# A change to a kernel

A Trainium2 kernel in Tile for eight cores. Each change is traced through the code before it is run; then its result is given, and at the end why.

## The inputs

From the reference program:

~~~python
kernel_name = 'mk_adj_ffn_d1_adj_r2_0c1cb7'
~~~

The reference program's inputs, by name, type and shape, before any split over the cores:

~~~text
x: bfloat16 [8192, 128]
adj: bfloat16 [8192, 8192]
L0_gnn_W: bfloat16 [128, 128]
L0_ffn_W_fx: bfloat16 [512, 128]
L0_ffn_b_fx: bfloat16 [512]
L0_ffn_W_x: bfloat16 [512, 128]
L0_ffn_b_x: bfloat16 [512]
L0_ffn_W_slice: bfloat16 [64, 64]
L0_ffn_b_slice: bfloat16 [64]
L0_ffn_temperature: bfloat16 [1, 8, 1, 1]
L0_ffn_hy_in_w: bfloat16 [1168, 512]
L0_ffn_hy_conv_w: bfloat16 [640, 3]
L0_ffn_hy_conv_b: bfloat16 [640]
L0_ffn_hy_dt_bias: bfloat16 [8]
L0_ffn_hy_A_log: bfloat16 [8]
L0_ffn_hy_D: bfloat16 [8]
L0_ffn_hy_fcD_w: bfloat16 [8, 512]
L0_ffn_hy_norm_w: bfloat16 [512]
L0_ffn_hy_out_w: bfloat16 [512, 512]
L0_ffn_out_w: bfloat16 [128, 512]
L0_ffn_out_b: bfloat16 [128]
~~~

## The kernel

This version passes the check below.

~~~python
import numpy as np
import concourse.bass as bass
import concourse.tile as tile
from concourse import mybir
B = mybir.dt.bfloat16
F = mybir.dt.float32
U = mybir.dt.uint32
ACT = mybir.ActivationFunctionType
ALU = mybir.AluOpType
AX = mybir.AxisListType
GROUPS = [list(range(8))]
def input_shard_spec():
    rows = ("core_a", "core_b", "hbm")
    return {"x": (rows, None), "adj": (rows, None)}
def _consts():
    p = np.arange(128)
    ident = np.eye(128)
    e4 = (p[:, None] % 32 == np.arange(32)[None, :])
    half = p // 64
    r = p % 64
    same = half[:, None] == half[None, :]
    fw = half == 0
    lm = same & np.where(fw[:, None], r[:, None] > r[None, :], r[:, None] < r[None, :])
    t = np.arange(64)
    rm = np.where(fw[:, None], r[:, None] <= t[None, :] - 1, r[:, None] >= t[None, :] + 1)
    id2 = r[:, None] == t[None, :]
    sel = np.zeros((128, 128))
    sel[0] = 1
    sel[32] = 1
    parts = [ident, e4, lm, rm, same, id2, sel]
    offs, o = [], 0
    for a in parts:
        offs.append((o, o + a.shape[1]))
        o += a.shape[1]
    return np.concatenate([a.astype(np.float32) for a in parts], axis=1), offs
def kernel(tc, ins, outs):
    nc = tc.nc
    w = {k[7:] if k.startswith("L0_ffn_") else k: v for k, v in ins.items()}
    x, adj, out = ins["x"], ins["adj"], outs[0]
    cnp, offs = _consts()
    NCON = cnp.shape[1]
    ctab = nc.inline_tensor(np.ascontiguousarray(cnp))
    KB = 1024
    with (
        tc.sbuf_pool(name="const", bufs=1) as cp,
        tc.sbuf_pool(name="keep", bufs=1) as kp,
        tc.sbuf_pool(name="big", bufs=1) as bigp,
        tc.sbuf_pool(name="stg", bufs=5) as stg,
        tc.psum_pool(name="psy", bufs=1) as psy,
        tc.psum_pool(name="psw", bufs=4) as psw,
        tc.psum_pool(name="psd", bufs=1) as psd,
    ):
        nc.scalar.preload_act_table_set("natural_log_exp_and_others")
        Sall = [kp.tile([128, 8, 128], B, name=f"Sall{t}") for t in range(8)]
        Urecv = kp.tile([128, 8, 264], B, name="Urecv")
        AT = [bigp.tile([128, 32, 128], U, name=f"AT{t}", offset=16 * KB * t) for t in range(8)]
        adjv = adj.rearrange("(q p t) (R s c) -> t q s p R c", q=4, p=32, t=8, R=8, s=4)
        stages = {}
        def issue(g):
            t, q = g // 4, g % 4
            st = stg.tile([128, 2048], B, name="st")
            stages[g] = st
            for s in range(4):
                pool = s == 3 or (s == 1 and q == 0)
                eng = nc.gpsimd if pool else nc.sync
                eng.dma_start(out=st[32 * s:32 * s + 32, :].rearrange("p (R c) -> p R c", R=8), in_=adjv[t, q, s])
        xo = kp.tile([128, 8, 128], B, name="xo")
        nc.scalar.dma_start(out=xo[:], in_=x.rearrange("(p t) d -> p t d", t=8))
        con = cp.tile([128, NCON], F, name="con")
        nc.scalar.dma_start(out=con[:], in_=ctab[:, :])
        for g in range(4):
            issue(g)
        conb = cp.tile([128, NCON], B, name="conb")
        def cf(i):
            return con[:, offs[i][0]:offs[i][1]]
        def cb(i):
            return conb[:, offs[i][0]:offs[i][1]]
        identb, e4f, lmf, rmf, rmb = cb(0), cf(1), cf(2), cf(3), cb(3)
        samef, id2f, selb = cf(4), cf(5), cb(6)
        onesb = cp.tile([128, 128], B, name="onesb")
        nc.vector.memset(onesb[:], 1.0)
        onesf = cp.tile([128, 1], F, name="onesf")
        nc.vector.memset(onesf[:], 1.0)
        o32 = cp.tile([128, 1], F, name="o32")
        nc.vector.memset(o32[:], 1.0 / 32)
        r512 = cp.tile([128, 1], B, name="r512")
        nc.vector.memset(r512[:], 1.0 / 512)
        epsb = cp.tile([128, 1], F, name="epsb")
        nc.vector.memset(epsb[:], 1e-5)
        cm = tc.collective(replica_groups=GROUPS, shared_outs=[s[:] for s in Sall] + [Urecv[:]], sems=9)
        cc = cm.__enter__()
        mv1 = kp.tile([128, 8, 2], F, name="mv1")
        for t in range(8):
            bs = cp.tile([128, 6], F, name="bs", bufs=2)
            nc.vector.bn_stats(bs[:], xo[:, t, :])
            nc.vector.bn_aggr(mv1[:, t, :], bs[:])
        nc.vector.tensor_copy(conb[:], con[:])
        negid = cp.tile([128, 128], B, name="negid")
        nc.vector.tensor_scalar(out=negid[:], in0=cf(0), scalar1=-1.0, scalar2=None, op0=ALU.mult)
        lr1 = kp.tile([128, 8], F, name="lr1")
        nc.scalar.activation(lr1[:], mv1[:, :, 1], ACT.Ln, bias=epsb[:])
        nc.vector.tensor_scalar(out=lr1[:], in0=lr1[:], scalar1=-0.5, scalar2=None, op0=ALU.mult)
        def load(name, shape, ap, eng=None):
            tl = cp.tile(shape, B, name=name)
            (eng or nc.gpsimd).dma_start(out=tl[:], in_=ap)
            return tl
        W = {}
        def row(ap, n):
            return ap.rearrange("(o c) -> o c", o=1)
        loads = [
            ("Wn", [128, 128], ins["L0_gnn_W"][:, :]),
            ("wx", [128, 4, 128], w["W_x"].rearrange("(k p) d -> p k d", p=128)),
            ("ws2", [64, 2, 64], w["W_slice"][:, :].unsqueeze(1).to_broadcast([64, 2, 64])),
            ("tmpb", [128, 8], w["temperature"].rearrange("a h b c -> (a b) (h c)").to_broadcast([128, 8])),
            ("bxc", [128, 4], w["b_x"].rearrange("(k p) -> p k", p=128)),
            ("bsl", [1, 2, 64], row(w["b_slice"], 64).unsqueeze(1).to_broadcast([1, 2, 64])),
            ("wfx", [128, 4, 128], w["W_fx"].rearrange("(k p) d -> p k d", p=128)),
            ("bfx", [128, 512], row(w["b_fx"], 512).to_broadcast([128, 512])),
            ("obr", [128, 128], row(w["out_b"], 128).to_broadcast([128, 128])),
            ("ow", [128, 512], w["out_w"][:, :]),
            ("fcn", [8, 512], w["hy_fcD_w"][:, :]),
            ("nwb", [128, 4], w["hy_norm_w"].rearrange("(k p) -> p k", p=128)),
            ("cwx", [128, 4, 3], w["hy_conv_w"][0:512, :].rearrange("(k p) t -> p k t", p=128)),
            ("cwy", [64, 2, 3], w["hy_conv_w"][512:640, :].rearrange("(k p) t -> p k t", p=64)),
            ("convb", [1, 640], row(w["hy_conv_b"], 640)),
            ("dtb", [1, 8], row(w["hy_dt_bias"], 8)),
            ("drow", [1, 8], row(w["hy_D"], 8)),
            ("alog", [128, 8], row(w["hy_A_log"], 8).to_broadcast([128, 8])),
        ]
        def emit_loads(n):
            for _ in range(n):
                if loads:
                    nm, shp, ap = loads.pop(0)
                    W[nm] = load(nm, shp, ap)
        WT = cp.tile([128, 128], B, name="WT")
        Wl = cp.tile([128, 8, 64], B, name="Wl")
        bcr = cp.tile([128, 512], B, name="bcr")
        WfxT = cp.tile([128, 4, 128], B, name="WfxT")
        owbd = cp.tile([128, 4, 2, 128], B, name="owbd")
        wsbd = cp.tile([128, 2, 64], B, name="wsbd")
        rtemp = cp.tile([128, 8], F, name="rtemp")
        fc8 = cp.tile([128, 4, 8], B, name="fc8")
        nwf = cp.tile([128, 4], F, name="nwf")
        cwf = cp.tile([128, 6, 3], F, name="cwf")
        drep = cp.tile([1, 8, 64], B, name="drep")
        Arow = cp.tile([128, 8], F, name="Arow")
        dia = cp.tile([128, 6, 3, 128], B, name="dia")
        def prep_f():
            for k in range(6):
                pn = 128 if k < 4 else 64
                nc.gpsimd.tensor_tensor(out=dia[0:pn, k, :, 0:pn], in0=identb[0:pn, 0:pn].unsqueeze(1).to_broadcast([pn, 3, pn]),
                                        in1=cwf[0:pn, k, :].unsqueeze(2).to_broadcast([pn, 3, pn]), op=ALU.mult)
        def prep_a():
            pw = psw.tile([128, 1024], B, name="pw", tag="w")
            nc.tensor.transpose(pw[:, 0:128], W["Wn"][:], identb)
            nc.tensor.transpose(pw[:, 128:192], W["ws2"][:].rearrange("p a b -> p (a b)"), identb[0:64, 0:64])
            nc.scalar.copy(WT[:], pw[:, 0:128])
            nc.gpsimd.memset(wsbd[:], 0.0)
            for a in range(2):
                nc.scalar.copy(wsbd[64 * a:64 * a + 64, a, :], pw[64 * a:64 * a + 64, 128:192])
            nc.vector.tensor_scalar(out=rtemp[:], in0=W["tmpb"][:], scalar1=1e-6, scalar2=None, op0=ALU.max)
            nc.vector.reciprocal(rtemp[:], rtemp[:])
        def prep_b():
            wsf = wsbd[:].rearrange("p a g -> p (a g)")
            pwl = psw.tile([128, 512], F, name="pwl", tag="w")
            for j in range(4):
                nc.tensor.matmul(pwl[:, 128 * j:128 * j + 128], W["wx"][:, j, :], wsf, start=True, stop=True, skip_group_check=True)
            nc.vector.tensor_tensor(out=Wl[:], in0=pwl[:].rearrange("p (h g) -> p h g", h=8), in1=rtemp[:].unsqueeze(2).to_broadcast([128, 8, 64]), op=ALU.mult)
        def prep_c():
            wsf = wsbd[:].rearrange("p a g -> p (a g)")
            pbc = psw.tile([128, 512], F, name="pbc", tag="w")
            for j in range(4):
                nc.tensor.matmul(pbc[0:1, 128 * j:128 * j + 128], W["bxc"][:, j:j + 1], wsf, start=True, stop=False, skip_group_check=True)
                nc.tensor.matmul(pbc[0:1, 128 * j:128 * j + 128], onesb[0:1, 0:1], W["bsl"][:].rearrange("p a g -> p (a g)"), start=False, stop=True, skip_group_check=True)
            bcf = cp.tile([1, 8, 64], F, name="bcf")
            nc.vector.tensor_tensor(out=bcf[:], in0=pbc[0:1, :].rearrange("p (h g) -> p h g", h=8), in1=rtemp[0:1, :].unsqueeze(2).to_broadcast([1, 8, 64]), op=ALU.mult)
            nc.gpsimd.memset(bcr[:], 0.0)
            bcf2 = bcf[:].rearrange("p h g -> p (h g)")
            nc.gpsimd.tensor_copy(bcr[0:1, :], bcf2)
            nc.gpsimd.tensor_tensor(out=bcr[32:33, :], in0=bcf2, in1=bcr[0:1, :], op=ALU.subtract)
        def prep_d():
            pw = psw.tile([128, 1024], B, name="pw", tag="w")
            for k in range(4):
                nc.tensor.transpose(pw[:, 128 * k:128 * k + 128], W["wfx"][:, k, :], identb)
            nc.scalar.copy(WfxT[:].rearrange("p k d -> p (k d)"), pw[:, 0:512])
        def prep_e():
            pw = psw.tile([128, 1024], B, name="pw", tag="w")
            for k in range(4):
                nc.tensor.transpose(pw[:, 128 * k:128 * k + 128], W["ow"][:, 128 * k:128 * k + 128], identb)
            for k in range(4):
                nc.tensor.transpose(pw[:, 512 + 8 * k:520 + 8 * k], W["fcn"][:, 128 * k:128 * k + 128], identb[0:8, 0:8])
            nc.gpsimd.memset(owbd[:], 0.0)
            for a in range(2):
                nc.scalar.copy(owbd[64 * a:64 * a + 64, :, a, :], pw[64 * a:64 * a + 64, 0:512].rearrange("p (k d) -> p k d", k=4))
            nc.scalar.copy(fc8[:].rearrange("p k h -> p (k h)"), pw[:, 512:544])
            nc.gpsimd.tensor_copy(nwf[:], W["nwb"][:])
            nc.gpsimd.tensor_copy(cwf[:, 0:4, :], W["cwx"][:])
            nc.gpsimd.tensor_copy(cwf[0:64, 4:6, :], W["cwy"][:])
            nc.gpsimd.tensor_copy(drep[:], W["drow"][:].unsqueeze(2).to_broadcast([1, 8, 64]))
            nc.vector.tensor_scalar(out=Arow[:], in0=W["alog"][:], scalar1=80.0, scalar2=None, op0=ALU.min)
            nc.scalar.activation(Arow[:], Arow[:], ACT.Exp)
        yps = [psy.tile([128, 512], F, name=f"yps{h}") for h in range(2)]
        dis = kp.tile([128, 8], F, name="dis")
        ldg = kp.tile([128, 8], F, name="ldg")
        def mm(i, tj, R):
            nc.tensor.matmul(yps[i // 4][:, 128 * (i % 4):128 * (i % 4) + 128], Sall[tj][:, R, :],
                             AT[i][:].bitcast(B).rearrange("p k (i r) -> p k i r", r=2)[:, 4 * R + tj // 2, :, tj % 2],
                             start=False, stop=False, skip_group_check=True)
        for t in range(8):
            degp = kp.tile([128, 2], F, name="degp", bufs=2)
            dps = psd.tile([128, 1], F, name="dps")
            for q in range(4):
                g = 4 * t + q
                if g + 4 < 32:
                    issue(g + 4)
                if t == 7 and q == 1:
                    for R in range(8):
                        for i in range(7):
                            mm(i, 6, R)
                st = stages.pop(g)
                if q < 2:
                    j1 = kp.tile([128, 2048], B, name="j1")
                    nc.scalar.activation(j1[:], st[:], ACT.Copy, accum_out=degp[:, q:q + 1])
                nc.vector.transpose(AT[t][:, :, 32 * q:32 * q + 32].rearrange("p (R b) i -> p R b i", b=4),
                                    st[:].bitcast(U).rearrange("p (R i b) -> p R b i", R=8, b=4))
                if q < 2:
                    nc.tensor.matmul(dps[32 * q:32 * q + 32, :], e4f, degp[:, q:q + 1], start=True, stop=True)
                else:
                    psr = psd.tile([128, 128], F, name="stp", tag="stp")
                    for m in range(4):
                        for c in range(4):
                            nc.tensor.matmul(psr[32 * c:32 * c + 32, :], onesb[:, 0:32], AT[t][:, 8 * c + 2 * m:8 * c + 2 * m + 2, 32 * q:32 * q + 32].bitcast(B),
                                             start=(m == 0), stop=(m == 3), skip_group_check=True)
                    rq = kp.tile([128, 32], F, name="rq", bufs=2)
                    nc.vector.tensor_reduce(out=rq[:], in_=psr[:].rearrange("p (k i r) -> p i k r", k=2, r=2), op=ALU.add, axis=AX.XY)
                    nc.tensor.matmul(dps[32 * q:32 * q + 32, :], rq[:], o32[:], start=True, stop=True)
            nc.scalar.activation(ldg[:, t:t + 1], dps[:], ACT.Ln, bias=onesf[:])
            rsd = kp.tile([128, 1], F, name="rsd", bufs=2)
            nc.scalar.activation(rsd[:], ldg[:, t:t + 1], ACT.Exp, scale=-0.5, bias=lr1[:, t:t + 1])
            S = kp.tile([128, 128], B, name="S", bufs=2)
            nc.vector.tensor_scalar(out=S[:], in0=xo[:, t, :], scalar1=mv1[:, t, 0:1], scalar2=rsd[:], op0=ALU.subtract, op1=ALU.mult)
            inc = cc.remote_dma_broadcast_einops(Sall[t][:], S[:], remote_sem=cc.sems[t], repeat="R p f -> S p R f")
            cc.wait_inc(cc.sems[t], inc, acquire=[Sall[t][:]])
            if t < 7:
                emit_loads(4)
            if t == 3:
                prep_a()
            elif t == 4:
                prep_b()
                prep_c()
            elif t == 5:
                prep_d()
            elif t == 6:
                prep_e()
            nc.tensor.matmul(yps[t // 4][:, 128 * (t % 4):128 * (t % 4) + 128], S[:], identb,
                             start=(t % 4 == 0), stop=False, skip_group_check=True)
            for tj in range(t):
                if tj == t - 1 and t < 7:
                    continue
                for R in range(8):
                    mm(t, tj, R)
            if 0 < t < 7:
                for R in range(8):
                    for i in range(t + 1):
                        mm(i, t - 1, R)
        nc.scalar.activation(dis[:], ldg[:], ACT.Exp, scale=-0.5)
        inst = []
        for k0, n in ((0, 4), (4, 4)):
            s_ = stg.tile([128, 4, 512], B, name="wst", tag="st")
            nc.gpsimd.dma_start(out=s_[:, 0:n, :], in_=w["hy_in_w"][128 * k0:128 * (k0 + n), :].rearrange("(k p) c -> p k c", p=128))
            inst.append(s_)
        s_ = stg.tile([128, 4, 512], B, name="wst", tag="st")
        nc.gpsimd.dma_start(out=s_[:, 0, :], in_=w["hy_in_w"][1024:1152, :])
        nc.gpsimd.dma_start(out=s_[0:16, 1, :], in_=w["hy_in_w"][1152:1168, :])
        inst.append(s_)
        hyo = stg.tile([128, 4, 512], B, name="wst", tag="st")
        nc.gpsimd.dma_start(out=hyo[:], in_=w["hy_out_w"].rearrange("(k p) c -> p k c", p=128))
        prep_f()
        off = [0]
        def bt(shape, dt, name):
            sz = {B: 2, F: 4}[dt]
            n = sz
            for s_ in shape[1:]:
                n *= s_
            o_ = off[0]
            off[0] += (n + 31) // 32 * 32
            return bigp.tile(shape, dt, name=name, offset=o_)
        def ring(n, shape, dt, name):
            tl = [bt(shape, dt, f"{name}{i}") for i in range(n)]
            return lambda i: tl[i % n]
        yTr = ring(3, [128, 128], B, "yT")
        rlr = ring(3, [128, 128], F, "rl")
        x1 = [bt([128, 128], F, f"x1_{t}") for t in range(8)]
        xn2 = [bt([128, 128], B, f"xn2_{t}") for t in range(8)]
        xTr = ring(8, [128, 128], B, "xT")
        if off[0] > 16 * KB:
            raise AssertionError(off[0])
        off[0] = 16 * KB
        exr = ring(3, [128, 8, 64], B, "ex")
        sw = [bt([128, 512], B, f"sw{t}") for t in range(8)]
        off[0] = 32 * KB
        inwT = [bt([128, 4, 1024 if a == 0 else 144], B, f"inwT{a}") for a in range(2)]
        off[0] = 48 * KB
        swT = bt([128, 4, 8, 128], B, "swT")
        st_sb = bt([128, 512], B, "st_sb")
        Us = bt([128, 264], B, "Us")
        off[0] = 64 * KB
        Fm = bt([128, 4, 2, 512], B, "Fm")
        off[0] = 80 * KB
        x1b = bt([128, 8, 128], F, "x1b")
        os_ = bt([128, 8, 128], B, "os_")
        stp = psd.tile([128, 512], F, name="stp", tag="stp")
        pu = psd.tile([128, 260], F, name="dps", tag="dps")
        mv2 = kp.tile([128, 8, 2], F, name="mv2")
        rs2 = kp.tile([128, 8], F, name="rs2")
        seq = [0, 4, 1, 5, 2, 6, 3, 7]
        def stage_a(n):
            t = seq[n]
            yT = yTr(n)
            nc.scalar.copy(yT[:], yps[t // 4][:, 128 * (t % 4):128 * (t % 4) + 128])
            po = psw.tile([128, 128], F, name="po", tag="w")
            nc.tensor.matmul(po[:], yT[:], WT[:], start=True, stop=True)
            rl = rlr(n)
            nc.scalar.activation(rl[:], po[:], ACT.Relu, scale=dis[:, t:t + 1])
            nc.gpsimd.tensor_tensor(out=x1[t][:], in0=rl[:], in1=xo[:, t, :], op=ALU.add)
        def stage_b(n):
            t = seq[n]
            bs = kp.tile([128, 6], F, name="bs2", bufs=3)
            nc.vector.bn_stats(bs[:], x1[t][:])
            nc.vector.bn_aggr(mv2[:, t, :], bs[:])
            nc.scalar.activation(rs2[:, t:t + 1], mv2[:, t, 1:2], ACT.Ln, bias=epsb[:])
            nc.scalar.activation(rs2[:, t:t + 1], rs2[:, t:t + 1], ACT.Exp, scale=-0.5)
            nc.vector.tensor_scalar(out=xn2[t][:], in0=x1[t][:], scalar1=mv2[:, t, 0:1], scalar2=rs2[:, t:t + 1], op0=ALU.subtract, op1=ALU.mult)
            pt = psw.tile([128, 128], B, name="pt", tag="w")
            nc.tensor.transpose(pt[:], xn2[t][:], identb)
            nc.scalar.copy(xTr(n)[:], pt[:])
        pls = {}
        def stage_c(n):
            t = seq[n]
            pl = psw.tile([128, 8, 64], F, name="pl", tag="w")
            pls[n] = pl
            plf = pl[:].rearrange("p h g -> p (h g)")
            nc.tensor.matmul(plf, xTr(n)[:], Wl[:].rearrange("p h g -> p (h g)"), start=True, stop=False)
            nc.tensor.matmul(plf, selb, bcr[:], start=False, stop=True)
            mx = kp.tile([128, 8], B, name="mx", bufs=3)
            nc.vector.tensor_reduce(out=mx[:], in_=pl[:], op=ALU.max, axis=AX.X)
            nc.tensor.matmul(pl[:], negid[:], mx[:].unsqueeze(2).to_broadcast([128, 8, 64]), start=False, stop=True, skip_group_check=True)
            ex = exr(n)
            nc.scalar.activation(ex[:], pl[:], ACT.Exp)
        def stage_d(n):
            t = seq[n]
            ex = exr(n)
            sm = kp.tile([128, 8], F, name="sm", bufs=3)
            nc.vector.tensor_reduce(out=sm[:], in_=ex[:], op=ALU.add, axis=AX.X)
            nc.vector.reciprocal(sm[:], sm[:])
            nc.gpsimd.tensor_tensor(out=sw[t][:].rearrange("p (h g) -> p h g", h=8), in0=ex[:], in1=sm[:].unsqueeze(2).to_broadcast([128, 8, 64]), op=ALU.mult)
        def stage_e(n):
            t = seq[n]
            nc.tensor.matmul(stp[:], xn2[t][:], sw[t][:], start=(n == 0), stop=(n == 7))
            for h in range(8):
                pa = 64 * (h % 2)
                nc.tensor.matmul(pu[pa:pa + 64, 64 * (h // 2):64 * (h // 2) + 64], W["bfx"][:, 64 * h:64 * h + 64], sw[t][:, 64 * h:64 * h + 64],
                                 start=(n == 0 and h < 2), stop=False, skip_group_check=True)
            for j in range(4):
                nc.tensor.matmul(pu[:, 256 + j:257 + j], sw[t][:, 128 * j:128 * j + 128], onesb[:, 0:1], start=False, stop=False, skip_group_check=True)
        def prep_inw(kt):
            pw = psw.tile([128, 1024], B, name="pw", tag="w")
            if kt < 4:
                for k in range(8):
                    nc.tensor.transpose(pw[:, 128 * k:128 * k + 128], inst[k // 4][:, k % 4, 128 * kt:128 * kt + 128], identb)
                nc.scalar.copy(inwT[0][:, kt, :], pw[:])
            else:
                for k in range(4):
                    nc.tensor.transpose(pw[:, 144 * k:144 * k + 128], inst[2][:, 0, 128 * k:128 * k + 128], identb)
                    nc.tensor.transpose(pw[:, 144 * k + 128:144 * k + 144], inst[2][0:16, 1, 128 * k:128 * k + 128], identb[0:16, 0:16])
                nc.scalar.copy(inwT[1][:].rearrange("p k c -> p (k c)"), pw[:, 0:576])
        for n in range(8):
            t = seq[n]
            for R in range(8):
                mm(t, 7, R)
            if n > 0:
                stage_a(n - 1)
            if n > 2:
                stage_b(n - 3)
        stage_a(7)
        pb, pc, pd_, pe_ = 5, 0, 0, 0
        for n in range(8):
            stage_c(n)
            if n + 5 < 8:
                stage_b(n + 5)
            if n > 0:
                stage_d(n - 1)
            if n > 1:
                stage_e(n - 2)
            if 2 <= n < 7:
                prep_inw(n - 2)
        stage_d(7)
        stage_e(6)
        stage_e(7)
        nc.vector.tensor_copy(st_sb[:, 0:256], stp[:, 0:256])
        nc.scalar.copy(st_sb[:, 256:512], stp[:, 256:512])
        for h in range(8):
            pa = 64 * (h % 2)
            nc.tensor.matmul(pu[pa:pa + 64, 64 * (h // 2):64 * (h // 2) + 64], WfxT[:].rearrange("p k d -> p (k d)")[:, 64 * h:64 * h + 64], st_sb[:, 64 * h:64 * h + 64], start=False, stop=True, skip_group_check=True)
        nc.vector.tensor_copy(Us[:, 0:260], pu[:])
        nc.vector.tensor_tensor(out=Us[:, 260:264], in0=pu[:, 256:260], in1=Us[:, 256:260], op=ALU.subtract)
        inc = cc.remote_dma_broadcast_einops(Urecv[:], Us[:], remote_sem=cc.sems[8], repeat="R p f -> S p R f")
        cc.wait_inc(cc.sems[8], inc, acquire=[Urecv[:]])
        cm.__exit__(None, None, None)
        for kt in range(4):
            for jh in range(2):
                pf = psw.tile([128, 2, 2, 128], F, name="pf", tag="w")
                for j in range(2):
                    nc.tensor.matmul(pf[:, j, :, :], hyo[:, 2 * jh + j, 128 * kt:128 * kt + 128], owbd[:, 2 * jh + j, :, :], start=True, stop=True, skip_group_check=True)
                nc.scalar.activation(Fm[:, kt, :, 256 * jh:256 * jh + 256].rearrange("p a (j d) -> p j a d", j=2), pf[:], ACT.Copy, scale=nwf[:, kt:kt + 1])
        for j in range(4):
            pt = psw.tile([128, 1024], B, name="pt2", tag="w")
            for t in range(8):
                nc.tensor.transpose(pt[:, 128 * t:128 * t + 128], sw[t][:, 128 * j:128 * j + 128], identb)
            nc.vector.tensor_copy(swT[:, j, :, :].rearrange("p t i -> p (t i)"), pt[:])
        for t in range(8):
            nc.gpsimd.tensor_tensor(out=x1b[:, t, :], in0=x1[t][:], in1=W["obr"][:], op=ALU.add)
        class wk:
            @staticmethod
            def tile(shape, dt, name, bufs=1):
                return bt(shape, dt, name)
        off[0] = 86 * KB
        if True:
            pus = psw.tile([128, 4, 64], F, name="pus", tag="w")
            pusf = pus[:].rearrange("p j g -> p (j g)")
            for R in range(8):
                nc.tensor.matmul(pusf, identb, Urecv[:, R, 0:256], start=(R == 0), stop=(R == 7))
            sn = wk.tile([128, 4], F, name="sn")
            nc.vector.tensor_reduce(out=sn[:], in_=Urecv[:, :, 256:264].rearrange("p r (l j) -> p j r l", l=2), op=ALU.add, axis=AX.XY)
            nc.vector.tensor_scalar(out=sn[:], in0=sn[:], scalar1=1e-5, scalar2=None, op0=ALU.add)
            nc.vector.reciprocal(sn[:], sn[:])
            dg = wk.tile([128, 4, 64], F, name="dg")
            nc.vector.tensor_tensor(out=dg[:], in0=id2f.unsqueeze(1).to_broadcast([128, 4, 64]), in1=sn[:].unsqueeze(2).to_broadcast([128, 4, 64]), op=ALU.mult)
            prp = psw.tile([128, 4, 64], F, name="prp", tag="w")
            nc.tensor.matmul(prp[:].rearrange("p j g -> p (j g)"), samef, dg[:].rearrange("p j g -> p (j g)"), start=True, stop=True)
            rep = wk.tile([128, 4, 64], F, name="rep")
            nc.scalar.copy(rep[:], prp[:])
            uT = wk.tile([128, 4, 64], B, name="uT")
            nc.vector.tensor_tensor(out=uT[:], in0=pus[:], in1=rep[:], op=ALU.mult)
            dtb, convb = W["dtb"], W["convb"]
            pdt = psd.tile([128, 8], F, name="dps", tag="dps")
            for d in range(2):
                o_ = pdt[64 * d:64 * d + 64, :]
                for kt in range(4):
                    nc.tensor.matmul(o_, uT[:, kt, :], inwT[1][:, kt, 128 + 8 * d:136 + 8 * d], start=(kt == 0), stop=False, skip_group_check=True)
                nc.tensor.matmul(o_, onesb[0:1, 0:64], dtb[:], start=False, stop=True, skip_group_check=True)
            px0 = psw.tile([128, 6, 64], F, name="px0", tag="w")
            for k in range(6):
                for kt in range(4):
                    if k < 4:
                        lh, n = inwT[0][:, kt, 512 + 128 * k:640 + 128 * k], 128
                    else:
                        lh, n = inwT[1][:, kt, 64 * (k - 4):64 * (k - 4) + 64], 64
                    nc.tensor.matmul(px0[0:n, k, :], lh, uT[:, kt, :], start=(kt == 0), stop=(kt == 3), skip_group_check=True)
            xb = wk.tile([128, 6, 66], B, name="xb", bufs=1)
            nc.gpsimd.memset(xb[:], 0.0)
            nc.scalar.copy(xb[0:64, 4:6, 2:66], px0[0:64, 4:6, :])
            nc.vector.tensor_copy(xb[:, 0:4, 2:66], px0[:, 0:4, :])
            pz = psw.tile([128, 4, 64], F, name="pz", tag="w")
            for k in range(4):
                for kt in range(4):
                    nc.tensor.matmul(pz[:, k, :], inwT[0][:, kt, 128 * k:128 * k + 128], uT[:, kt, :], start=(kt == 0), stop=(kt == 3), skip_group_check=True)
            pxb = psw.tile([128, 6, 64], F, name="pxb", tag="w")
            for k in (4, 5, 0, 1, 2, 3):
                lo, n = (128 * k, 128) if k < 4 else (512 + 64 * (k - 4), 64)
                for tap in range(3):
                    nc.tensor.matmul(pxb[0:n, k, :], dia[0:n, k, tap, 0:n], xb[0:n, k, tap:tap + 64], start=(tap == 0), stop=False, skip_group_check=True)
                nc.tensor.matmul(pxb[0:n, k, :], convb[:, lo:lo + n], onesb[0:1, 0:64], start=False, stop=True, skip_group_check=True)
            def sig(dst, src):
                nc.scalar.activation(dst, src, ACT.Exp, scale=-1.0)
                nc.scalar.activation(dst, dst, ACT.Ln, bias=onesf[0:dst.shape[0], :])
                nc.scalar.activation(dst, dst, ACT.Exp, scale=-1.0)
            nab = wk.tile([128, 8], F, name="nab")
            dtm = wk.tile([128, 8], F, name="dtm")
            nc.vector.tensor_scalar(out=dtm[:], in0=pdt[:], scalar1=0.0, scalar2=None, op0=ALU.max)
            nc.vector.scalar_tensor_tensor(out=nab[:], in0=dtm[:], scalar=-2.0, in1=pdt[:], op0=ALU.mult, op1=ALU.add)
            nc.scalar.activation(nab[:], nab[:], ACT.Exp)
            nc.scalar.activation(nab[:], nab[:], ACT.Ln, bias=onesf[:])
            dt = wk.tile([128, 8], F, name="dt")
            nc.vector.tensor_tensor(out=dt[:], in0=nab[:], in1=dtm[:], op=ALU.add)
            ar = wk.tile([128, 8], F, name="ar")
            nc.vector.tensor_tensor(out=ar[:], in0=dt[:], in1=Arow[:], op=ALU.mult)
            nc.vector.tensor_scalar(out=ar[:], in0=ar[:], scalar1=110.0, scalar2=None, op0=ALU.min)
            ra = wk.tile([128, 8, 64], F, name="ra")
            nc.vector.tensor_tensor(out=ra[:], in0=rmf.unsqueeze(1).to_broadcast([128, 8, 64]), in1=ar[:].unsqueeze(2).to_broadcast([128, 8, 64]), op=ALU.mult)
            pe = psw.tile([128, 8, 64], F, name="pe", tag="w")
            nc.tensor.matmul(pe[:].rearrange("p h t -> p (h t)"), lmf, ra[:].rearrange("p h t -> p (h t)"), start=True, stop=True)
            dec = wk.tile([128, 8, 64], B, name="dec")
            nc.scalar.activation(dec[:], pe[:], ACT.Exp, scale=-1.0)
            xs = wk.tile([128, 4, 2, 64], B, name="xs")
            bc = wk.tile([64, 2, 68], B, name="bcT")
            nc.vector.memset(bc[:], 0.0)
            e = wk.tile([128, 6, 64], F, name="sie")
            sig(e[0:64, 4:6, :], pxb[0:64, 4:6, :])
            sig(e[:, 0:4, :], pxb[:, 0:4, :])
            nc.vector.tensor_tensor(out=bc[:, :, 2:66], in0=pxb[0:64, 4:6, :], in1=e[0:64, 4:6, :], op=ALU.mult)
            nc.vector.tensor_tensor(out=xs[:, :, 0, :], in0=pxb[:, 0:4, :], in1=e[:, 0:4, :], op=ALU.mult)
            nc.vector.tensor_copy(xs[:, :, 1, :], xs[:, :, 0, :])
            pg = psd.tile([128, 64], F, name="stp", tag="stp")
            nc.tensor.matmul(pg[0:64, :], bc[:, 0, 2:66], bc[:, 1, 1:65], start=True, stop=True, skip_group_check=True)
            nc.tensor.matmul(pg[64:128, :], bc[:, 0, 2:66], bc[:, 1, 3:67], start=True, stop=True, skip_group_check=True)
            gm = wk.tile([128, 64], B, name="gm")
            nc.vector.tensor_tensor(out=gm[:], in0=pg[:], in1=rmf, op=ALU.mult)
            MT = wk.tile([128, 8, 64], B, name="MT")
            nc.vector.tensor_tensor(out=MT[:], in0=dec[:], in1=gm[:].unsqueeze(1).to_broadcast([128, 8, 64]), op=ALU.mult)
            pxn = psw.tile([128, 512], B, name="pxn", tag="w")
            for k in range(4):
                nc.tensor.transpose(pxn[:, 128 * k:128 * k + 128], xs[:, k, :, :].rearrange("p a t -> p (a t)"), identb)
            xdt = wk.tile([128, 8, 64], B, name="xdt")
            nc.vector.tensor_tensor(out=xdt[:], in0=pxn[:].rearrange("p (h c) -> p h c", h=8), in1=dt[:].unsqueeze(2).to_broadcast([128, 8, 64]), op=ALU.mult)
            pfc = psw.tile([128, 4, 64], F, name="pfc", tag="w")
            for k in range(4):
                for kt in range(4):
                    for a in range(2):
                        nc.tensor.matmul(pfc[64 * a:64 * a + 64, k, :], fc8[:, kt, 2 * k + a:2 * k + a + 1].to_broadcast([128, 64]), xs[:, kt, 0, :], start=(kt == 0), stop=False, skip_group_check=True)
                nc.tensor.matmul(pfc[:, k, :], drep[:, 2 * k:2 * k + 2, :].rearrange("p a c -> p (a c)"), onesb[0:1, 0:64], start=False, stop=True, skip_group_check=True)
            zs = wk.tile([128, 4, 64], F, name="zs")
            sig(zs[:], pz[:])
            nc.vector.tensor_tensor(out=zs[:], in0=pz[:], in1=zs[:], op=ALU.mult)
            py = psy.tile([128, 4, 64], F, name="yps0", tag="yps0")
            for h in range(8):
                pa = 64 * (h % 2)
                nc.tensor.matmul(py[pa:pa + 64, h // 2, :], xdt[:, h, :], MT[:, h, :], start=True, stop=True, skip_group_check=True)
            ys = wk.tile([128, 4, 64], F, name="ys")
            nc.vector.tensor_tensor(out=ys[:], in0=pfc[:], in1=xs[:, :, 0, :], op=ALU.mult)
            nc.vector.tensor_tensor(out=ys[:], in0=py[:], in1=ys[:], op=ALU.add)
            yg = wk.tile([128, 4, 64], B, name="yg")
            nc.vector.tensor_tensor(out=yg[:], in0=ys[:], in1=zs[:], op=ALU.mult)
            sq = wk.tile([128, 4, 2, 64], B, name="sq")
            for d in range(2):
                nc.scalar.activation(sq[:, :, d, :], yg[:], ACT.Square)
            prs = psd.tile([128, 8], F, name="dps", tag="dps")
            for kt in range(4):
                nc.tensor.matmul(prs[:, 0:1], sq[:, kt, :, :].rearrange("p a t -> p (a t)"), r512[:], start=(kt == 0), stop=(kt == 3))
            rs3 = wk.tile([128, 1], F, name="rs3")
            nc.scalar.activation(rs3[:], prs[:, 0:1], ACT.Ln, bias=epsb[:])
            nc.scalar.activation(rs3[:], rs3[:], ACT.Exp, scale=-0.5)
            pm = psw.tile([128, 512], F, name="pm", tag="w")
            for kt in range(4):
                for par in range(2):
                    nc.tensor.matmul(pm[64 * par:64 * par + 64, :], yg[:, kt, :], Fm[:, kt, par, :], start=(kt == 0), stop=(kt == 3), skip_group_check=True)
            Ms = wk.tile([128, 4, 128], B, name="Ms")
            nc.vector.tensor_scalar(out=Ms[:].rearrange("p j d -> p (j d)"), in0=pm[:], scalar1=rs3[:], scalar2=None, op0=ALU.mult)
            for hf in range(2):
                pq = psw.tile([128, 4, 128], F, name="pq", tag="w")
                for t4 in range(4):
                    for j in range(4):
                        nc.tensor.matmul(pq[:, t4, :], swT[:, j, 4 * hf + t4, :], Ms[:, j, :], start=(j == 0), stop=(j == 3), skip_group_check=True)
                nc.vector.tensor_tensor(out=os_[:, 4 * hf:4 * hf + 4, :], in0=pq[:], in1=x1b[:, 4 * hf:4 * hf + 4, :], op=ALU.add)
            orecv = bigp.tile([128, 8, 1024], B, name="orecv", offset=112 * KB)
            _gather(tc, nc, os_, orecv, out)
def _gather(tc, nc, Os, orecv, out):
    with tc.collective(replica_groups=GROUPS, shared_outs=[orecv[:]], sems=1) as c2:
        inc = c2.remote_dma_broadcast_einops(orecv[:], Os[:].rearrange("p t d -> p (t d)"), remote_sem=c2.sems[0], repeat="R p f -> S p R f")
        c2.wait_inc(c2.sems[0], inc, acquire=[orecv[:]])
    ov = out.rearrange("(R p t) d -> R p (t d)", R=8, t=8)
    for R in range(8):
        [nc.sync, nc.scalar][R % 2].dma_start(out=ov[R], in_=orecv[:, R, :])
~~~

## The check

Each version is built for the chip and then run in the instruction-level simulator with its race detector on. The run must end, and the outputs must be finite and agree with the reference within bounds. A version can fail by a data race, a semaphore race, a deadlock, NaN or inf, wrong values, a read of memory that it has not written, or a refusal by the build. The simulator fills memory that was never written with NaN and refuses most reads of bytes that still belong to an earlier tile. Tile gives a tile its slot at its first write; tiles of one tag take their slots in the order in which the code first writes them, while other ready work may be reordered; a deadlock over slots is found when the kernel is built. The race detector takes semaphore waits and drains, with what follows from them, as order. Queue order serves between TensorE's matmuls and transposes, except in the row-tile case below; on another engine it does not order a compute instruction's write after an earlier compute instruction's read, whatever the distance. It also counts as data races, when nothing orders them, two engines on one PSUM bank and 32-partition quadrant, reads included; two matmuls from different row tiles of one tiling mode into one bank and quadrant; and two Pool instructions in which different Q7 cores both read or both write the same 16 partitions, the cores being counted from each operand's start partition. A wait on an engine's compute instruction covers its earlier compute instructions. Most reads of SBUF or PSUM bytes last written under another tensor's name are refused, padding included.

## Change 1, to the kernel above

~~~diff
--- before.py
+++ after.py
@@ -45,7 +45,7 @@
         tc.sbuf_pool(name="const", bufs=1) as cp,
         tc.sbuf_pool(name="keep", bufs=1) as kp,
         tc.sbuf_pool(name="big", bufs=1) as bigp,
-        tc.sbuf_pool(name="stg", bufs=5) as stg,
+        tc.sbuf_pool(name="stg", bufs=3) as stg,
         tc.psum_pool(name="psy", bufs=1) as psy,
         tc.psum_pool(name="psw", bufs=4) as psw,
         tc.psum_pool(name="psd", bufs=1) as psd,
@@ -54,22 +54,35 @@
         Sall = [kp.tile([128, 8, 128], B, name=f"Sall{t}") for t in range(8)]
         Urecv = kp.tile([128, 8, 264], B, name="Urecv")
         AT = [bigp.tile([128, 32, 128], U, name=f"AT{t}", offset=16 * KB * t) for t in range(8)]
+        adjp = adj.rearrange("(q p u t) (R s c) -> u q s p (t R) c", q=4, p=32, u=4, t=2, R=8, s=4)
         adjv = adj.rearrange("(q p t) (R s c) -> t q s p R c", q=4, p=32, t=8, R=8, s=4)
-        stages = {}
-        def issue(g):
-            t, q = g // 4, g % 4
-            st = stg.tile([128, 2048], B, name="st")
-            stages[g] = st
-            for s in range(4):
-                pool = s == 3 or (s == 1 and q == 0)
-                eng = nc.gpsimd if pool else nc.sync
-                eng.dma_start(out=st[32 * s:32 * s + 32, :].rearrange("p (R c) -> p R c", R=8), in_=adjv[t, q, s])
+        units = []
+        for tp in range(2):
+            units += [[(2 * tp, q), (2 * tp + 1, q)] for q in range(4)]
+        for t in range(4, 8):
+            units += [[(t, 0), (t, 1)], [(t, 2), (t, 3)]]
+        tiles = {}
+        def issue(u):
+            if u >= len(units):
+                return
+            st = stg.tile([128, 2, 2048], B, name="st")
+            tiles[u] = st
+            (t, q), (t2, q2) = units[u]
+            if t2 != t:
+                for s in range(4):
+                    nc.sync.dma_start(out=st[32 * s:32 * s + 32, :, :].rearrange("p t (R c) -> p (t R) c", R=8),
+                                      in_=adjp[t // 2, q, s])
+            else:
+                for hf, (t, q) in enumerate(units[u]):
+                    for s in range(4):
+                        eng = nc.gpsimd if s == 3 else nc.sync
+                        eng.dma_start(out=st[32 * s:32 * s + 32, hf, :].rearrange("p (R c) -> p R c", R=8), in_=adjv[t, q, s])
         xo = kp.tile([128, 8, 128], B, name="xo")
         nc.scalar.dma_start(out=xo[:], in_=x.rearrange("(p t) d -> p t d", t=8))
         con = cp.tile([128, NCON], F, name="con")
         nc.scalar.dma_start(out=con[:], in_=ctab[:, :])
-        for g in range(4):
-            issue(g)
+        issue(0)
+        issue(1)
         conb = cp.tile([128, NCON], B, name="conb")
         def cf(i):
             return con[:, offs[i][0]:offs[i][1]]
@@ -144,7 +157,6 @@
         cwf = cp.tile([128, 6, 3], F, name="cwf")
         drep = cp.tile([1, 8, 64], B, name="drep")
         Arow = cp.tile([128, 8], F, name="Arow")
-        dia = cp.tile([128, 6, 3, 128], B, name="dia")
         def prep_f():
             for k in range(6):
                 pn = 128 if k < 4 else 64
@@ -206,34 +218,33 @@
             nc.tensor.matmul(yps[i // 4][:, 128 * (i % 4):128 * (i % 4) + 128], Sall[tj][:, R, :],
                              AT[i][:].bitcast(B).rearrange("p k (i r) -> p k i r", r=2)[:, 4 * R + tj // 2, :, tj % 2],
                              start=False, stop=False, skip_group_check=True)
-        for t in range(8):
-            degp = kp.tile([128, 2], F, name="degp", bufs=2)
+        pend = []
+        fin = {}
+        def emit_mm(n):
+            for _ in range(min(n, len(pend))):
+                mm(*pend.pop(0))
+        def rowsum(t, q, st):
+            if q < 2:
+                j1 = kp.tile([128, 2048], B, name="j1")
+                nc.scalar.activation(j1[:], st, ACT.Copy, accum_out=fin[t][:, q:q + 1])
+                return
+            psr = psd.tile([128, 2, 128], F, name="stp", tag="stp") if q == 2 else fin[t, 2]
+            fin[t, 2] = psr
+            for m in range(4):
+                for c in range(4):
+                    nc.tensor.matmul(psr[32 * c:32 * c + 32, q - 2, :], onesb[:, 0:32], AT[t][:, 8 * c + 2 * m:8 * c + 2 * m + 2, 32 * q:32 * q + 32].bitcast(B),
+                                     start=(m == 0), stop=(m == 3), skip_group_check=True)
+        def finish(t):
+            rq = kp.tile([128, 2, 32], F, name="rq", bufs=2)
+            psr = fin.pop((t, 2))
+            nc.vector.tensor_reduce(out=rq[:], in_=psr[:].rearrange("p a (k i r) -> p a i k r", k=2, r=2), op=ALU.add, axis=AX.XY)
             dps = psd.tile([128, 1], F, name="dps")
+            degp = fin.pop(t)
             for q in range(4):
-                g = 4 * t + q
-                if g + 4 < 32:
-                    issue(g + 4)
-                if t == 7 and q == 1:
-                    for R in range(8):
-                        for i in range(7):
-                            mm(i, 6, R)
-                st = stages.pop(g)
-                if q < 2:
-                    j1 = kp.tile([128, 2048], B, name="j1")
-                    nc.scalar.activation(j1[:], st[:], ACT.Copy, accum_out=degp[:, q:q + 1])
-                nc.vector.transpose(AT[t][:, :, 32 * q:32 * q + 32].rearrange("p (R b) i -> p R b i", b=4),
-                                    st[:].bitcast(U).rearrange("p (R i b) -> p R b i", R=8, b=4))
                 if q < 2:
                     nc.tensor.matmul(dps[32 * q:32 * q + 32, :], e4f, degp[:, q:q + 1], start=True, stop=True)
                 else:
-                    psr = psd.tile([128, 128], F, name="stp", tag="stp")
-                    for m in range(4):
-                        for c in range(4):
-                            nc.tensor.matmul(psr[32 * c:32 * c + 32, :], onesb[:, 0:32], AT[t][:, 8 * c + 2 * m:8 * c + 2 * m + 2, 32 * q:32 * q + 32].bitcast(B),
-                                             start=(m == 0), stop=(m == 3), skip_group_check=True)
-                    rq = kp.tile([128, 32], F, name="rq", bufs=2)
-                    nc.vector.tensor_reduce(out=rq[:], in_=psr[:].rearrange("p (k i r) -> p i k r", k=2, r=2), op=ALU.add, axis=AX.XY)
-                    nc.tensor.matmul(dps[32 * q:32 * q + 32, :], rq[:], o32[:], start=True, stop=True)
+                    nc.tensor.matmul(dps[32 * q:32 * q + 32, :], rq[:, q - 2, :], o32[:], start=True, stop=True)
             nc.scalar.activation(ldg[:, t:t + 1], dps[:], ACT.Ln, bias=onesf[:])
             rsd = kp.tile([128, 1], F, name="rsd", bufs=2)
             nc.scalar.activation(rsd[:], ldg[:, t:t + 1], ACT.Exp, scale=-0.5, bias=lr1[:, t:t + 1])
@@ -241,41 +252,51 @@
             nc.vector.tensor_scalar(out=S[:], in0=xo[:, t, :], scalar1=mv1[:, t, 0:1], scalar2=rsd[:], op0=ALU.subtract, op1=ALU.mult)
             inc = cc.remote_dma_broadcast_einops(Sall[t][:], S[:], remote_sem=cc.sems[t], repeat="R p f -> S p R f")
             cc.wait_inc(cc.sems[t], inc, acquire=[Sall[t][:]])
-            if t < 7:
-                emit_loads(4)
-            if t == 3:
-                prep_a()
-            elif t == 4:
-                prep_b()
-                prep_c()
-            elif t == 5:
-                prep_d()
-            elif t == 6:
-                prep_e()
             nc.tensor.matmul(yps[t // 4][:, 128 * (t % 4):128 * (t % 4) + 128], S[:], identb,
                              start=(t % 4 == 0), stop=False, skip_group_check=True)
             for tj in range(t):
-                if tj == t - 1 and t < 7:
-                    continue
-                for R in range(8):
-                    mm(t, tj, R)
-            if 0 < t < 7:
-                for R in range(8):
-                    for i in range(t + 1):
-                        mm(i, t - 1, R)
+                pend.extend((t, tj, R) for R in range(8))
+            if t < 7:
+                pend.extend((i, t, R) for R in range(8) for i in range(t + 1))
+        preps = {(4, 0): [prep_a], (4, 3): [prep_b], (5, 0): [prep_c], (5, 2): [prep_d], (6, 0): [prep_e]}
+        ET = mybir.EngineType
+        done = []
+        with tc.manual_schedule(engines={ET.PE, ET.Activation, ET.DVE, ET.Pool, ET.SP}):
+            slot = 0
+            for u, un in enumerate(units):
+                issue(u + 2)
+                for hf, (t, q) in enumerate(un):
+                    st = tiles[u][:, hf, :]
+                    if t not in fin:
+                        fin[t] = kp.tile([128, 2], F, name="degp", bufs=3)
+                    nc.vector.transpose(AT[t][:, :, 32 * q:32 * q + 32].rearrange("p (R b) i -> p R b i", b=4),
+                                        st.bitcast(U).rearrange("p (R i b) -> p R b i", R=8, b=4))
+                    for tt in done:
+                        finish(tt)
+                    done = []
+                    for f in preps.get((t, q), []):
+                        f()
+                    if t < 4:
+                        emit_mm(-(-len(pend) // max(1, 8 - (slot % 8))))
+                    else:
+                        emit_mm(-(-len(pend) // (4 - q)))
+                    rowsum(t, q, st)
+                    if u < 6 and slot > 0:
+                        emit_loads(2)
+                    if q == 3:
+                        done.append(t)
+                    slot += 1
+            for tt in done:
+                finish(tt)
+            emit_mm(len(pend))
         nc.scalar.activation(dis[:], ldg[:], ACT.Exp, scale=-0.5)
-        inst = []
-        for k0, n in ((0, 4), (4, 4)):
-            s_ = stg.tile([128, 4, 512], B, name="wst", tag="st")
-            nc.gpsimd.dma_start(out=s_[:, 0:n, :], in_=w["hy_in_w"][128 * k0:128 * (k0 + n), :].rearrange("(k p) c -> p k c", p=128))
-            inst.append(s_)
-        s_ = stg.tile([128, 4, 512], B, name="wst", tag="st")
-        nc.gpsimd.dma_start(out=s_[:, 0, :], in_=w["hy_in_w"][1024:1152, :])
-        nc.gpsimd.dma_start(out=s_[0:16, 1, :], in_=w["hy_in_w"][1152:1168, :])
-        inst.append(s_)
-        hyo = stg.tile([128, 4, 512], B, name="wst", tag="st")
-        nc.gpsimd.dma_start(out=hyo[:], in_=w["hy_out_w"].rearrange("(k p) c -> p k c", p=128))
-        prep_f()
+        wa = stg.tile([128, 8, 512], B, name="wst", tag="st")
+        nc.gpsimd.dma_start(out=wa[:], in_=w["hy_in_w"][0:1024, :].rearrange("(k p) c -> p k c", p=128))
+        wb = stg.tile([128, 8, 512], B, name="wst", tag="st")
+        nc.gpsimd.dma_start(out=wb[:, 0, :], in_=w["hy_in_w"][1024:1152, :])
+        nc.gpsimd.dma_start(out=wb[0:16, 1, :], in_=w["hy_in_w"][1152:1168, :])
+        nc.gpsimd.dma_start(out=wb[:, 4:8, :], in_=w["hy_out_w"].rearrange("(k p) c -> p k c", p=128))
+        hyo = wb[:, 4:8, :]
         off = [0]
         def bt(shape, dt, name):
             sz = {B: 2, F: 4}[dt]
@@ -306,6 +327,7 @@
         Us = bt([128, 264], B, "Us")
         off[0] = 64 * KB
         Fm = bt([128, 4, 2, 512], B, "Fm")
+        dia = bt([128, 6, 3, 128], B, "dia")
         off[0] = 80 * KB
         x1b = bt([128, 8, 128], F, "x1b")
         os_ = bt([128, 8, 128], B, "os_")
@@ -367,12 +389,12 @@
             pw = psw.tile([128, 1024], B, name="pw", tag="w")
             if kt < 4:
                 for k in range(8):
-                    nc.tensor.transpose(pw[:, 128 * k:128 * k + 128], inst[k // 4][:, k % 4, 128 * kt:128 * kt + 128], identb)
+                    nc.tensor.transpose(pw[:, 128 * k:128 * k + 128], wa[:, k, 128 * kt:128 * kt + 128], identb)
                 nc.scalar.copy(inwT[0][:, kt, :], pw[:])
             else:
                 for k in range(4):
-                    nc.tensor.transpose(pw[:, 144 * k:144 * k + 128], inst[2][:, 0, 128 * k:128 * k + 128], identb)
-                    nc.tensor.transpose(pw[:, 144 * k + 128:144 * k + 144], inst[2][0:16, 1, 128 * k:128 * k + 128], identb[0:16, 0:16])
+                    nc.tensor.transpose(pw[:, 144 * k:144 * k + 128], wb[:, 0, 128 * k:128 * k + 128], identb)
+                    nc.tensor.transpose(pw[:, 144 * k + 128:144 * k + 144], wb[0:16, 1, 128 * k:128 * k + 128], identb[0:16, 0:16])
                 nc.scalar.copy(inwT[1][:].rearrange("p k c -> p (k c)"), pw[:, 0:576])
         for n in range(8):
             t = seq[n]
@@ -407,6 +429,7 @@
         inc = cc.remote_dma_broadcast_einops(Urecv[:], Us[:], remote_sem=cc.sems[8], repeat="R p f -> S p R f")
         cc.wait_inc(cc.sems[8], inc, acquire=[Urecv[:]])
         cm.__exit__(None, None, None)
+        prep_f()
         for kt in range(4):
             for jh in range(2):
                 pf = psw.tile([128, 2, 2, 128], F, name="pf", tag="w")
~~~

### Trace

1. The diff, in order.
   - `stg` goes from bufs=5 to 3.
   - `adjp` is a new paired view of `adj`. `units`, `tiles` and `issue(u)` replace `stages` and `issue(g)`, and `st` becomes [128, 2, 2048].
   - `issue(0)` and `issue(1)` replace four issues.
   - `dia` leaves the `const` pool and becomes a `bt` tile after `Fm`.
   - The t/q loop becomes `pend`, `fin`, `emit_mm`, `rowsum` and `finish`. `psr` grows to [128, 2, 128] on tag `stp`, `rq` to [128, 2, 32], and `degp` gets bufs=3.
   - The main loop is placed in `tc.manual_schedule` over PE, Activation, DVE, Pool and SP. The preps and loads move into it.
   - `wa` and `wb` replace `inst` and the separate `hyo` tile. `prep_inw` reads them.
   - `prep_f()` moves after `cm.__exit__`.

2. SBUF space. `stg` was 5 × 4096 = 20480 bytes per partition and is now 3 × 8192 = 24576, so +4096. `dia` takes 6·3·128·2 = 4608 out of `const`. `rq` adds 2 × 128 = 256 and one `degp` slot adds a small padded block. The net change is close to zero or negative. In `big`, `Fm` is 4·2·512·2 = 8192 bytes at 64 KiB, ending at 72 KiB. `dia` follows to 76.5 KiB, below `off[0] = 80 * KB`. No space fault.

3. Is `adjp` a legal view? The column strides are c: 1, s: 256, R: 1024, and a row has 8·4·256 = 8192 elements. With t innermost in the row split, the t stride is 8192 = 8 × 1024, so `(t R)` merges into 16 steps of 1024. On the destination t steps 2048 and R steps 256, and 8 × 256 = 2048, so it merges too. The row is q·256 + p·8 + 2u + t, the same as the old q·256 + p·8 + t. The index `adjp[t // 2, q, s]` picks u. Data and shapes agree.

4. `st` slots. Units 0 and 1 are issued before the loop, and at u=0 `issue(2)` takes the third slot. At u=1 `issue(3)` takes unit 0's slot, whose readers (two transposes and two Copy activations at q=0) stand earlier in the code. At u=8 `issue(10)` needs unit 7's slot, also already read. The last issues return at `u >= len(units)`. This ring can advance by itself.

5. `units` has four pairs for t=0,1, then four for t=2,3, then two for each t from 4 to 7, so 16 in all. For the pairs the (t, q) order is (0,0),(1,0),(0,1),(1,1),(0,2),(1,2),(0,3),(1,3).

6. `degp`. `fin[0]` and `fin[1]` are both live in the pair, with bufs=3, and `fin.pop(t)` in `finish` is the last read. `fin[2]` takes the third slot. `fin[3]` reuses slot 0, first written at slot 9, and `finish(0)` was emitted at slot 7. That one works.

7. `psr`. The line is `psr = psd.tile([128, 2, 128], F, name="stp", tag="stp") if q == 2 else fin[t, 2]`. Pool `psd` has bufs=1, so tag `stp` has one slot. PSUM cannot hide another: 2 banks in `psy`, 4 in `psw` and 2 in `psd` make 8.
   - Slot 4, (0,2): `rowsum(0, 2)` makes psr0 and PE writes half 0. psr0 holds the only `stp` slot.
   - Slot 5, (1,2): q == 2 again, so `rowsum(1, 2)` makes psr1. Its first matmul needs the slot.
   - When does psr0 let go? Its remaining accessors are the matmuls of `rowsum(0, 3)` at slot 6, which write `psr[..., 1, :]`, and the `tensor_reduce` in `finish(0)`. `done.append(0)` happens at slot 6 (q == 3), so `finish(0)` is emitted at slot 7, after the transpose of (1,3).
   - So psr1's first matmul waits for a DVE reduce that waits for PE matmuls standing after psr1's first matmul in the code.

8. Could reordering rescue this? Without a fixed order, `rowsum(0, 3)` needs only the transpose of (0,3), which depends on unit 3's load, and neither depends on psr1. PE could run it first. But the loop sits inside `with tc.manual_schedule(engines={ET.PE, ET.Activation, ET.DVE, ET.Pool, ET.SP})`. By name and argument this holds each listed engine to the written order, PE included. Under that reading PE stands at psr1's first matmul, with `rowsum(0, 3)` behind it on the same engine, and the cycle is closed. The old code had no such overlap: each q ≥ 2 made its own `psr`, reduced on the next line.

9. Does t=4..7 share it? The order is (4,2),(4,3), then `finish(4)` at (5,0), then psr5 at (5,2). No overlap there. The pair t=2,3 repeats the fault.

10. The accumulation chain. `finish(t)` emits the S matmul with `start=(t % 4 == 0)`, then extends `pend` with (t, tj) for tj < t, and with (i, t) for i ≤ t. No `mm` reaches a bank before its start: i=4 first enters at `finish(4)`. Through t=6, each (i, tj) appears once; tj=7 stays in the later loop `mm(t, 7, R)`. Counts are right.

11. Loads. `emit_loads(2)` runs for slots 1 to 11, that is up to 22 for 18 entries, so all are traced before `prep_a` at (4,0). `prep_b` at (4,3) needs `wsbd` from `prep_a`, which is earlier. `prep_e` at (6,0) writes `cwf`, before `prep_f`.

12. `wa`, `wb` and `dia`. `prep_inw` reads `wa[:, k, ...]` (written whole), `wb[:, 0, :]` and `wb[0:16, 1, ...]`, each loaded. `hyo = wb[:, 4:8, :]` is loaded too. `dia[0:pn, ...]` is written by Pool and read over the same ranges, and the write waits for AT4's release since the tiles overlap. Nothing wrong found here.

13. Weighing. One certain structural conflict remains: two live `psr` tiles on the one `stp` slot, in units 2 and 6, with PE's written order putting the second tile's first write ahead of the first tile's last accesses. That is found when slots are assigned at the build, ahead of any simulation. The only doubt is whether `manual_schedule` allows PE to reorder. The forecast is a deadlock over the `stp` slot.

Verdict before the run: it deadlocks (chance of passing: 4 in 100).

### Result

The version deadlocked.

~~~text
concourse.bass_interp.DeadlockException: Deadlock detected!
Tile stp_275 (needed by I-276, InstMatmult from kernel.py::235) is waiting for a slot of tag 'stp' (without tag= or offset=, a tile's tag is its name) of pool 'psd' (bufs=1); all of that tag's slots are held by stp_253.
Tile st_408 (needed by I-409, InstDMACopy from kernel.py::73) is waiting for a slot of tag 'st' (without tag= or offset=, a tile's tag is its name) of pool 'stg' (bufs=3); all of that tag's slots are held by st_247, st_296, st_366.
If the tiles on a line above must be live at the same time, raise bufs= for their tag or give some of them another tag.
Core 0, ins I-277, InstMatmult from kernel.py::235 deadlocked waiting for instruction I-276, InstMatmult from kernel.py::235 to start in instruction I-277
Core 0, ins I-278, InstMatmult from kernel.py::235 deadlocked waiting for instruction I-277, InstMatmult from kernel.py::235 to start in instruction I-278
Core 0, ins I-280, InstMatmult from kernel.py::235 deadlocked waiting for instruction I-279, InstMatmult from kernels/tile_own_2
~~~

## Trying a fix

Steps 7 and 8 found this fault: `stp_275` is psr1 of (1,2), wanted by I-276, and `stp_253` is psr0 in `psd` with bufs=1. The `st_408` line follows from the stalled readers. All eight banks are taken, so both row sums of a pair must share one bank-sized tile.

~~~diff
--- before.py
+++ after.py
@@ -229,6 +229,12 @@
                 nc.scalar.activation(j1[:], st, ACT.Copy, accum_out=fin[t][:, q:q + 1])
                 return
-            psr = psd.tile([128, 2, 128], F, name="stp", tag="stp") if q == 2 else fin[t, 2]
-            fin[t, 2] = psr
+            if q == 2:
+                if t < 4 and t % 2 == 1:
+                    fin[t, 2] = fin.pop((t - 1, 3))
+                else:
+                    pair = psd.tile([128, 4, 128], F, name="stp", tag="stp")
+                    fin[t, 2] = pair[:, 0:2, :]
+                    fin[t, 3] = pair[:, 2:4, :]
+            psr = fin[t, 2]
             for m in range(4):
                 for c in range(4):
@@ -238,5 +244,5 @@
             rq = kp.tile([128, 2, 32], F, name="rq", bufs=2)
             psr = fin.pop((t, 2))
-            nc.vector.tensor_reduce(out=rq[:], in_=psr[:].rearrange("p a (k i r) -> p a i k r", k=2, r=2), op=ALU.add, axis=AX.XY)
+            nc.vector.tensor_reduce(out=rq[:], in_=psr.rearrange("p a (k i r) -> p a i k r", k=2, r=2), op=ALU.add, axis=AX.XY)
             dps = psd.tile([128, 1], F, name="dps")
             degp = fin.pop(t)
~~~

One [128, 4, 128] tile is 2048 bytes, exactly a bank, and serves (0,2), (1,2), (0,3) and (1,3); the next pair starts after finish(1). Each accumulation group ends before another `start=True` clears the bank's bits, and its data stay. The reduce of finish(0) precedes rowsum(1, 3) in the code, so the bank accesses are serialized without a cycle. A second fault hidden behind the deadlock, such as an order conflict in the later units, is the main risk. Chance of passing: 72 in 100.

The patched version passed the check.

The run confirms that one tile per pair removes the cycle and that no second fault shows; the patched version was not run on a chip. The patch cures the fault. `rowsum(1, 3)` waits for `finish(0)`'s reduce in the shared bank, but in the fixed order it waits for it anyway: the `dps` matmuls of `finish(0)` that read `rq` stand before it on PE. "must share" is too strong: giving each half a tile of its own and reducing it after its own matmuls, as before the change, also frees the slot. The sentence on accumulation groups holds only per 32-partition quadrant: the loop over `c` keeps four groups open in the bank at once, one in each quadrant, and a `start=True` clears the bits of its own quadrant alone.

## Why change 1 failed

A tag whose tiles have `bufs=1` has one slot, and a second tile of that tag can be written first only after the last access of the tile that holds it. The code and the message give that rule; in a fixed order, those accesses that are on the engine of that first write must also stand ahead of it. Before the change each `psr` was reduced on the line after its matmuls, so no two were live together.

On a chip. The build stops while the instructions are being ordered, so no program exists and nothing reaches a chip.

The trace in hindsight. The forecast was right, and step 7 decided it. Step 8 rested on a guess, that `manual_schedule` holds PE to the written order; the deadlock bears it out, since in a free order `rowsum(0, 3)` could have run first. Step 4 holds for the `st` ring taken alone: its wait in the message comes downstream of the `stp` block.

To carry over. When a change interleaves tiles under a fixed schedule, take each tag, in SBUF or PSUM, with its `bufs` = N. At the first write of a further tile, at least one of the N tiles in that tag's slots must have no access left that stands behind that write on its engine or waits for work that does; for `bufs=1` that is the tile before it.
